# A change to a kernel

A Trainium2 kernel in raw Bass. Each change is traced through the code before it is run; then its result is given, and at the end why.

## The inputs

From the reference program:

~~~python
kernel_name = 'mk_dlrm_tower_d1_rec_r8_151c11'
~~~

The reference program's inputs, by name, type and shape:

~~~text
r_dense_t: float32 [512, 256]
ids: int32 [512, 26]
tbl_0: float32 [12500, 64]
tbl_1: float32 [1000, 64]
tbl_2: float32 [12500, 64]
tbl_3: float32 [1000, 64]
tbl_4: float32 [1000, 64]
tbl_5: float32 [125000, 64]
tbl_6: float32 [125000, 64]
tbl_7: float32 [12500, 64]
tbl_8: float32 [125000, 64]
tbl_9: float32 [12500, 64]
tbl_10: float32 [1000, 64]
tbl_11: float32 [1250, 64]
tbl_12: float32 [1000, 64]
tbl_13: float32 [12500, 64]
tbl_14: float32 [1250, 64]
tbl_15: float32 [1000, 64]
tbl_16: float32 [12500, 64]
tbl_17: float32 [1000, 64]
tbl_18: float32 [1250, 64]
tbl_19: float32 [1000, 64]
tbl_20: float32 [1000, 64]
tbl_21: float32 [1000, 64]
tbl_22: float32 [1000, 64]
tbl_23: float32 [12500, 64]
tbl_24: float32 [12500, 64]
tbl_25: float32 [1000, 64]
W_top1: float32 [768, 512]
b_top1: float32 [512]
W_top2: float32 [512, 256]
b_top2: float32 [256]
W_top3: float32 [256, 1]
L0_rec_Wd: float32 [128, 256]
L0_rec_gd: float32 [128]
L0_rec_bd: float32 [128]
L0_rec_Ws: float32 [128, 64]
L0_rec_gs: float32 [128]
L0_rec_bs: float32 [128]
L0_rec_Wsi: float32 [32, 26]
L0_rec_gsi: float32 [32]
L0_rec_bsi: float32 [32]
L0_rec_Wl: float32 [512, 528]
L0_rec_gl: float32 [512]
L0_rec_bl: float32 [512]
~~~

## The kernel

This version passes the check below. Parts that the changes do not touch are left out, as marked.

~~~python
from contextlib import ExitStack
import numpy as np
import concourse.bass as bass
from concourse import mybir
VOCAB = [12500, 1000, 12500, 1000, 1000, 125000, 125000, 12500, 125000, 12500, 1000, 1250, 1000,
         12500, 1250, 1000, 12500, 1000, 1250, 1000, 1000, 1000, 1000, 12500, 12500, 1000]
B, NF, D, E, PJ = 512, len(VOCAB), 64, 128, 32
DENSE, UO, USED, H1, H2 = 256, 512, 384, 512, 256
P = 128
NBLK = B // P
HALF = P // 2
NPAIR = HALF * NF // P
US = 512 // PJ
UNITS = HALF // US
NU = NBLK * UNITS
NCOL = PJ + 2
QG = PJ // 4
G8 = 8
NL = 5
ZA = 3 * QG * G8
ZF = NCOL * G8
SPAN = 6
EPS = 1e-5
COLS = [("lbq", NL), ("lgq", NL), ("lbp", NL), ("lgp", NL), ("lh", NL), ("bp", 1), ("gp", 1), ("bs", 1), ("gd", 1), ("bd", 1),
        ("gl", USED // P), ("bl", USED // P), ("b1", H1 // P), ("b2", H2 // P), ("w3", H2 // P)]
def chunk_samples(c):
    return (P * c) // NF, (P * c + P - 1) // NF
def last_pair(m):
    return (US * NF * (m + 1) - 1) // P
def unit_pairs(m):
    return range(last_pair(m - 1) + 1 if m else 0, last_pair(m) + 1)
def pairs_of_rows():
    k = np.arange(P)
    low = [8 * r for r in range(3)]
    p = np.where(k < 64, k // 2, np.where(k < 112, 8 + (k - 64) // 2, 16 + (k - 112) // 2))
    r = np.where(k < 64, 0, np.where(k < 112, 1, 2))
    q = np.array(low)[r][:, None] + 4 * (k % 2)[:, None] + np.arange(4)
    first = np.concatenate([np.repeat(p[:, None], 4, axis=1), (16 + k // 8)[:, None]], axis=1)
    second = np.concatenate([q, (24 + k % 8)[:, None]], axis=1)
    return first, second
def build(nc, tables, index, consts, small, ws_t, gs_row, wsi_rows, dense_t, wd_t, wl, wlx, w1, w2, out):
    F32, I32 = mybir.dt.float32, mybir.dt.int32
    ALU, ACT, AX = mybir.AluOpType, mybir.ActivationFunctionType, mybir.AxisListType
    with ExitStack() as ctx:
        def sb(name, shape, dt=F32):
            return ctx.enter_context(nc.sbuf_tensor(name, shape, dt))
        def sem(name):
            return ctx.enter_context(nc.semaphore(name))
        def bank(name):
            return ctx.enter_context(nc.psum_tensor(name, [P, 512], F32))
        zscr = nc.dram_tensor("zscr", (2, 4, UNITS, P, QG * G8), F32, kind="Internal").ap()
        zscr9 = nc.dram_tensor("zscr9", (2, UNITS, P, 2 * G8), F32, kind="Internal").ap()
# ... lines 53 to 59 left out
        dense_sb = sb("dense_sb", [P, DENSE // P, B])
# ... lines 61 to 63 left out
        w1_sb = sb("w1_sb", [P, (USED + DENSE) // P, H1])
# ... lines 65 to 68 left out
        col = {}
# ... lines 70 to 83 left out
        bias = sb("bias", [P, PJ])
# ... lines 85 to 94 left out
        w1g = sb("w1g", [P, USED // P, H1])
        b1p = sb("b1p", [P, H1 // P])
# ... lines 97 to 116 left out
        T = sb("T", [P, 2, 2, HALF, NCOL])
# ... lines 118 to 122 left out
        uss = sb("uss", [P, 1])
        usd = sb("usd", [P, 1])
        urs = sb("urs", [P, 1])
        un = sb("un", [P, USED])
        znT = sb("znT", [P, USED // P, P])
        h1 = sb("h1", [P, H1 // P, P])
        h2 = sb("h2", [P, H2 // P, P])
        ysb = sb("ysb", [1, B])
        pA = [bank("pA0"), bank("pA1")]
        pV = [bank("pV0"), bank("pV1")]
        pT = [bank("pT0"), bank("pT1")]
        pZ, pU = bank("pZ"), bank("pU")
        def upper_bank(k):
            return pA[0] if k == NBLK - 1 else pU
        def turn_bank(k):
            return {NBLK - 1: pA[1], NBLK - 2: pV[0]}.get(k, pU)
        def hidden_part(k, m):
            if k == NBLK - 1:
                return (pT[1], pV[1], pU, pZ)[m][:, 0:P]
            return (pT[0] if k == NBLK - 2 else pU)[:, P * m:P * (m + 1)]
        def hidden2_part(k, m):
            if k == NBLK - 1:
                return (pA[1], pT[0])[m][:, 0:P]
            return (pV[0] if k == NBLK - 2 else pU)[:, P * m:P * (m + 1)]
        def answer_bank(k):
            return {NBLK - 1: pA[0], NBLK - 2: pV[0]}.get(k, pU)
        ld_index, ld_const, ld_cols, ld_ws, ld_gs, ld_wsi = map(
            sem, ["ld_index", "ld_const", "ld_cols", "ld_ws", "ld_gs", "ld_wsi"])
        ld_dense, ld_wd, ld_wlx, ld_w1, ld_w2 = map(sem, ["ld_dense", "ld_wd", "ld_wlx", "ld_w1", "ld_w2"])
        ld_wl = [sem(f"ld_wl{i}") for i in range(NL)]
        idx_ready, fills_ready, wsc_ready, wsic_ready, wexp_ready = map(
            sem, ["idx_ready", "fills_ready", "wsc_ready", "wsic_ready", "wexp_ready"])
        wt_done, wt_sb, gm_done, gbd_ready = map(sem, ["wt_done", "wt_sb", "gm_done", "gbd_ready"])
        x_done, x_var, x_std, x_norm = map(sem, ["x_done", "x_var", "x_std", "x_norm"])
        xT_done, xT_sb, xsum_done, xsum_sb = map(sem, ["xT_done", "xT_sb", "xsum_done", "xsum_sb"])
        bias_done, bias_sb, beye_ready, wb_done, wb_sb, wrow_done, w9_ready, w_ready, wlm_sum, gg_ready, w9_sum, w9_mean, w9c_ready = map(
            sem, ["bias_done", "bias_sb", "beye_ready", "wb_done", "wb_sb", "wrow_done", "w9_ready", "w_ready", "wlm_sum", "gg_ready", "w9_sum", "w9_mean", "w9c_ready"])
        w1_ready, b1_done, b1_ready = map(sem, ["w1_ready", "b1_done", "b1_ready"])
        gathered = [sem(f"gathered{i}") for i in range(NU)]
        r_done, r_sb, g_done, e_mul, e_sum, e_var, e_std, e_rs, s_sb = map(
            sem, ["r_done", "r_sb", "g_done", "e_mul", "e_sum", "e_var", "e_std", "e_rs", "s_sb"])
        v_done, v_sb, y_done, t1_sb, t_sq, t_var, t_std, t_rs, t_sb, xcol_sb, xrow_sb = map(
            sem, ["v_done", "v_sb", "y_done", "t1_sb", "t_sq", "t_var", "t_std", "t_rs", "t_sb", "xcol_sb", "xrow_sb"])
        z_done, zs_sb, zr_sb = map(sem, ["z_done", "zs_sb", "zr_sb"])
        zw = [sem("zw0"), sem("zw1")]
        u_done, u_sq, u_std, u_rs, u_sb = map(sem, ["u_done", "u_sq", "u_std", "u_rs", "u_sb"])
        zT_done, zT_sb, h1_done, h1_sb, h2_done, h2_sb, o_done, o_sb, out_done = map(
            sem, ["zT_done", "zT_sb", "h1_done", "h1_sb", "h2_done", "h2_sb", "o_done", "o_sb", "out_done"])
        setup = sem("setup")
        block = ctx.enter_context(nc.Block())
        LAST = NBLK - 1
        U0, U1, MLP, TOP, ANS = UNITS + 3, UNITS + 4, UNITS + 5, UNITS + 6, UNITS + 7
        READS = 12
        def unit_rows(n):
            k, m = divmod(n, UNITS)
            pairs = unit_pairs(m)
            return NPAIR * k + pairs[0], len(pairs)
        def block_at(step, lag):
            k, m = divmod(step - lag, UNITS)
            return k if m == 0 and 0 <= k < LAST - 1 else None
        def tile_T(n):
            k, m = divmod(n, UNITS)
            return T[:, k % 2, :, US * m:US * (m + 1), :]
        def ahead(k):
            return UNITS - 2 if k == LAST else UNITS - 1
        def products(queue, k, units):
            a, z = 4 * units[0], 4 * (units[-1] + 1)
            for r, row, p, count in [(0, 0, 0, 64), (1, 64, 8, 48), (2, 112, 16, 16)]:
                src = zscr[k % 2, r].rearrange("m (s p) (h f) -> (p h) (m s) f", p=PJ, h=2)
                queue.dma_start(zr[row:row + count, a:z], src[2 * p:2 * p + count, a:z]).then_inc(zr_sb, 16)
        def singles(queue, k, units):
            a, z = 4 * units[0], 4 * (units[-1] + 1)
            src = zscr[k % 2, 3].rearrange("m (s p) (i g) -> (p i) (m s) g", p=PJ, g=G8)
            queue.dma_start(zr4[:, a:z], src[16 * QG:, a:z]).then_inc(zr_sb, 16)
            for r in range(2):
                src = zscr9[k % 2].rearrange("m (s p) (q g) -> q p (m s) g", p=PJ, q=2)
                queue.dma_start(z9[PJ * r:PJ * (r + 1), a:z], src[r][:, a:z]).then_inc(zr_sb, 16)
        @block.sync
        def _(sp):
            for dst, src, done in [(idx_in[:], index, ld_index), (ws_sb[:], ws_t, ld_ws), (const[:], consts, ld_const),
                                   (wsi_sb[:], wsi_rows, ld_wsi), (gs_sb[:], gs_row, ld_gs), (cols[:], small, ld_cols),
                                   (wd_sb[:], wd_t, ld_wd), (dense_sb[:], dense_t, ld_dense), (wlx_sb[:], wlx, ld_wlx)]:
                sp.dma_start(dst, src).then_inc(done, 16)
            for j in range(NL):
                if j % 2 == 0:
                    sp.wait_ge(r_done, 1 + j // 2)
                sp.dma_start(wl_sb[:, j, :], wl[:, j, :]).then_inc(ld_wl[j], 16)
            for c in range((USED + DENSE) // P):
                if c % 3 == 0:
                    sp.wait_ge(r_done, 4 + c // 3)
                first = P * c if P * c < USED else P * c + UO - USED
                sp.dma_start(w1_sb[:, c, :], w1[first:first + P, :]).then_inc(ld_w1, 16)
            sp.dma_start(w2_sb[:], w2.rearrange("(c p) n -> p c n", p=P)).then_inc(ld_w2, 16)
            for n in range(NU):
                k, m = divmod(n, UNITS)
                if m == 0 and k >= 2:
                    sp.wait_ge(zr_sb, 16 * READS * (k - 1))
                sp.wait_ge(zs_sb, n + 1)
                sp.dma_start(zscr[k % 2, :, m].rearrange("r p f -> p r f"),
                             zs[:, n % 2, 0:4 * QG * G8].rearrange("p (r f) -> p r f", r=4)).then_inc(zw[n % 2], 16)
                sp.dma_start(zscr9[k % 2, m], zs[:, n % 2, 4 * QG * G8:]).then_inc(zw[n % 2], 16)
                if m == ahead(k) - 1:
                    sp.wait_ge(zw[n % 2], 32 * (n // 2 + 1))
                    sp.wait_ge(zw[(n - 1) % 2], 32 * ((n - 1) // 2 + 1))
                    if k:
                        sp.wait_ge(u_done, k)
                    products(sp, k, range(0, m + 1))
                    singles(sp, k, range(0, m + 1))
                if m == UNITS - 1:
                    sp.wait_ge(zw[n % 2], 32 * (n // 2 + 1))
                    sp.wait_ge(zw[(n - 1) % 2], 32 * ((n - 1) // 2 + 1))
                    products(sp, k, range(ahead(k), UNITS))
                    if k < LAST:
                        singles(sp, k, range(ahead(k), UNITS))
            sp.wait_ge(o_sb, NBLK)
            sp.dma_start(out, ysb[:]).then_inc(out_done, 16)
            sp.wait_ge(out_done, 16)
        @block.gpsimd
        def _(pool):
            pool.wait_ge(idx_ready, 1)
            for n in range(NU):
                first, count = unit_rows(n)
                for j in range(first, first + count):
                    for h in range(2):
                        pool.indirect_dma_start(
                            out=rows[:, j, h * D:(h + 1) * D], out_offset=None, in_=tables,
                            in_offset=bass.IndirectOffsetOnAxis(ap=idx[:, 2 * j + h:2 * j + h + 1], axis=0),
                        ).then_inc(gathered[n], 16)
        @block.tensor
        def _(pe):
            mm = nc.tensor.matmul
            NK = (USED + DENSE) // P
            def transposes(n):
                first, count = unit_rows(n)
                if n >= 2:
                    pe.wait_ge(e_mul, n - 1)
                pe.wait_ge(gathered[n], 32 * count)
                for j in range(count):
                    got = nc.tensor.transpose(pA[n % 2][:, P * j:P * (j + 1)], rows[:, first + j, :], ident)
                got.then_inc(r_done, 1)
            def gram(n):
                _, count = unit_rows(n)
                pe.wait_ge(r_sb, n + 1)
                for j in range(count):
                    got = mm(pA[n % 2][:, P * j:P * (j + 1)], rowsT[:, n % 2, j, :], gbd[:], start=True, stop=True)
                got.then_inc(g_done, 1)
# ... lines 269 to 284 left out
            def embed(n):
                pe.wait_ge(v_sb, n + 1)
                for h in range(2):
                    if n:
                        pe.wait_ge(t1_sb, 2 * (n - 1) + h + 1)
                    mm(pT[h][:], wscg[D * h:D * (h + 1), :], vsb[D * h:D * (h + 1), n % 2, :],
                       start=True, stop=True).then_inc(y_done, 1)
            def interact(n):
                k = n // UNITS
                t = tile_T(n)
                pe.wait_ge(t_sb, 2 * (n + 1))
                pe.wait_ge(xcol_sb, k + 1)
                if n:
                    pe.wait_ge(zs_sb, n)
                for g in range(G8):
                    for s in range(4):
                        h, i = s // 2, 2 * g + s % 2
                        got = mm(pZ[PJ * s:PJ * (s + 1), NCOL * g:NCOL * (g + 1)], t[:, h, i, 0:PJ], t[:, h, i, :],
                                 start=True, stop=True)
                got.then_inc(z_done, 1)
            def upper(k, part):
                if part[0] == 0:
                    if k and k != LAST:
                        pe.wait_ge(o_sb, k)
                    pe.wait_ge(zr_sb, 16 * READS * (k + 1))
                    pe.wait_ge(xrow_sb, k + 1)
                    if k == 0:
                        pe.wait_ge(w_ready, NL)
                        pe.wait_ge(w9c_ready, 1)
                for j in part:
                    if j < 4:
                        mm(upper_bank(k)[:], zr[:].rearrange("p a (g j) -> p (a g) j", j=4)[:, :, j], wg[:, j, :],
                           start=j == 0, stop=False)
                    elif j == 4:
                        mm(upper_bank(k)[:], zr4[:].rearrange("p a g -> p (a g)"), wg[:, j, :], start=False, stop=False)
                    else:
                        mm(upper_bank(k)[:], z9[:].rearrange("p a g -> p (a g)"), w9c[:],
                           start=False, stop=True).then_inc(u_done, 1)
            def turn(k):
                pe.wait_ge(u_sb, k + 1)
                for c in range(USED // P):
                    got = nc.tensor.transpose(turn_bank(k)[:, P * c:P * (c + 1)], un[:, P * c:P * (c + 1)], ident)
                got.then_inc(zT_done, 1)
            def hidden1_dense(k):
                if k < LAST - 1:
                    pe.wait_ge(zT_sb, k + 1)
                else:
                    pe.wait_ge(t1_sb, 2 * NU)
                if k == LAST:
                    pe.wait_ge(zs_sb, NU)
                    pe.wait_ge(u_sb, LAST)
                if k == 0:
                    pe.wait_ge(w1_ready, 1)
                for c in range(USED // P, NK):
                    for m in range(H1 // P):
                        mm(hidden_part(k, m), w1_sb[:, c, P * m:P * (m + 1)], dense_sb[:, c - USED // P, P * k:P * (k + 1)],
                           start=c == USED // P and (m == 0 or k == LAST), stop=False, skip_group_check=True)
            def hidden1(k):
                pe.wait_ge(zT_sb, k + 1)
                if k == LAST:
                    for m in range(H1 // P):
                        for c in range(USED // P):
                            got = mm(hidden_part(k, m), w1g[:, c, P * m:P * (m + 1)], znT[:, c, :],
                                     start=False, stop=c == USED // P - 1, skip_group_check=True)
                        got.then_inc(h1_done, 1)
                else:
                    for c in range(USED // P):
                        for m in range(H1 // P):
                            got = mm(hidden_part(k, m), w1g[:, c, P * m:P * (m + 1)], znT[:, c, :],
                                     start=False, stop=c == USED // P - 1, skip_group_check=True)
                            if c == USED // P - 1:
                                got.then_inc(h1_done, 1)
            def hidden2(k):
                if k == 0:
                    pe.wait_ge(ld_w2, 16)
                for m in range(H2 // P):
                    for c in range(H1 // P):
                        if m == 0 and (c == 0 or k == LAST):
                            pe.wait_ge(h1_sb, H1 // P * k + (c + 1 if k == LAST else H1 // P))
                        got = mm(hidden2_part(k, m), w2_sb[:, c, P * m:P * (m + 1)], h1[:, c, :],
                                 start=c == 0, stop=c == H1 // P - 1)
                    got.then_inc(h2_done, 1)
            def answer(k):
                for c in range(H2 // P):
                    if c == 0 or k == LAST:
                        pe.wait_ge(h2_sb, H2 // P * k + (c + 1 if k == LAST else H2 // P))
                    got = mm(answer_bank(k)[0:1, 0:P], col["w3"][:, c:c + 1], h2[:, c, :], start=c == 0, stop=c == H2 // P - 1)
                got.then_inc(o_done, 1)
            def x_turned():
                pe.wait_ge(x_norm, 1)
                pe.wait_ge(bias_sb, 1)
                for b in range(NBLK):
                    got = nc.tensor.transpose(pZ[:, P * b:P * (b + 1)], xn[:, b, :], ident)
                got.then_inc(xT_done, 1)
            def x_sums():
                pe.wait_ge(xT_sb, 1)
                mm(pU[64:65, :], ones[:, 0:1], xT[:], start=True, stop=True).then_inc(xsum_done, 1)
            def s_rows(part):
                if part[0] == 0:
                    pe.wait_ge(beye_ready, 1)
                    pe.wait_ge(xsum_sb, 1)
                for j in part:
                    pe.wait_ge(ld_wl[j], 16)
                    got = mm(pU[32:64, :], beye[:, 1, j, :], wl_sb[:, j, :], start=j == 0, stop=j == NL - 1)
                if part[-1] == NL - 1:
                    got.then_inc(wb_done, 1)
            def single_rows():
                pe.wait_ge(ld_wlx, 16)
                pe.wait_ge(wb_sb, 1)
                mm(pU[64:65, :], col["bp"][0:32, :], wlx_sb[:], start=True, stop=True)
                mm(pU[96:97, :], bp64[32:64, :], wbraw[32:64, :], start=True, stop=True).then_inc(wrow_done, 1)
            def hidden_bias():
                pe.wait_ge(ld_w1, 16 * NK)
                pe.wait_ge(w9_ready, 1)
                for m in range(H1 // P):
                    for c in range(USED // P):
                        got = mm(pU[:, m:m + 1], w1_sb[:, c, P * m:P * (m + 1)], col["bl"][:, c:c + 1],
                                 start=c == 0, stop=c == USED // P - 1)
                got.then_inc(b1_done, 1)
            pe.wait_ge(ld_const, 16)
            pe.wait_ge(wsc_ready, 1)
            nc.tensor.transpose(pA[0][:, 0:P], wsc[:], ident).then_inc(wt_done, 1)
            pe.wait_ge(wsic_ready, 1)
            pe.wait_ge(fills_ready, 1)
            mm(pZ[:, 0:PJ], ones[0:NF, :], wsic[0:NF, 0, :], start=True, stop=True).then_inc(bias_done, 1)
            pe.wait_ge(wt_sb, 1)
            mm(pA[1][:, 0:D], wsce[:], wsce[:, 0:D], start=True, stop=True).then_inc(gm_done, 1)
            pe.wait_ge(ld_dense, 16)
            pe.wait_ge(ld_wd, 16)
# ... lines 414 to 419 left out
            for n in range(NU + 1):
                if n < NU:
                    transposes(n)
                if n:
                    if n == 1:
                        pe.wait_ge(wexp_ready, 1)
                    mix(n - 1)
                if n < NU:
                    gram(n)
                if n == 0:
                    x_turned()
                if n == NU:
                    upper(LAST - 1, [2])
                if n:
                    embed(n - 1)
                if n == 0:
                    x_sums()
                if (k := block_at(n, MLP)) is not None:
                    turn(k)
                if (k := block_at(n, ANS)) is not None:
                    answer(k)
                if n >= 2:
                    interact(n - 2)
                if n == 3:
                    s_rows(range(0, 3))
                if n == 4:
                    s_rows(range(3, NL))
                if n == 5:
                    single_rows()
                if n == 6:
                    hidden_bias()
                if (k := block_at(n, TOP)) is not None:
                    hidden2(k)
                if (k := block_at(n, U0)) is not None:
                    upper(k, [0, 1, 2])
                if (k := block_at(n, U1)) is not None:
                    upper(k, [3, 4, 5])
                if (k := block_at(n, MLP)) is not None:
                    hidden1_dense(k)
                    hidden1(k)
                if n == NU - 1:
                    upper(LAST - 1, [0, 1])
                if n == NU:
                    upper(LAST - 1, [3, 4, 5])
            interact(NU - 1)
            hidden1_dense(LAST - 1)
            turn(LAST - 1)
            hidden1_dense(LAST)
            hidden1(LAST - 1)
            upper(LAST, range(0, NL + 1))
            hidden2(LAST - 1)
            turn(LAST)
            answer(LAST - 1)
            hidden1(LAST)
            hidden2(LAST)
            answer(LAST)
        @block.scalar
        def _(act):
            a = nc.scalar
            def turned_rows(n):
                _, count = unit_rows(n)
                if n >= 2:
                    act.wait_ge(g_done, n - 1)
                act.wait_ge(r_done, n + 1)
                a.copy(rowsT[:, n % 2, 0:count, :],
                       pA[n % 2][:, 0:P * count].rearrange("p (j r) -> p j r", r=P)).then_inc(r_sb, 1)
            def row_deviation(n):
                _, count = unit_rows(n)
                act.wait_ge(e_var, n + 1)
                a.activation(esd[:, 0:2 * count], evar[:, 1, 0:2 * count], ACT.Sqrt, bias=eps[:], scale=1.0).then_inc(e_std, 1)
            def mixed(n):
                if n >= 2:
                    act.wait_ge(y_done, 2 * (n - 1))
                act.wait_ge(v_done, n + 1)
                a.copy(vsb[:, n % 2, :], pV[n % 2][:]).then_inc(v_sb, 1)
            def squares(n):
                for h in range(2):
                    act.wait_ge(t1_sb, 2 * n + h + 1)
                    a.activation(t2[:, h], t1[:, n % 2, h], ACT.Square).then_inc(t_sq, 1)
            def deviations(n):
                for h in range(2):
                    act.wait_ge(t_var, 2 * n + h + 1)
                    a.activation(tsd[:, h], tss[:, h], ACT.Sqrt, bias=eps[:], scale=1.0 / PJ).then_inc(t_std, 1)
            def interactions(n):
                act.wait_ge(z_done, n + 1)
                if n >= 2:
                    act.wait_ge(zw[n % 2], 32 * (n // 2))
                got = pZ[:, 0:ZF].rearrange("p (g q) -> p g q", q=NCOL)
                a.copy(zs[:, n % 2, 0:ZA].rearrange("p (r g j) -> p g r j", g=G8, j=4),
                       got[:, :, 0:3 * QG].rearrange("p g (r j) -> p g r j", j=4))
                a.copy(zs[:, n % 2, ZA:].rearrange("p (q g) -> p g q", g=G8), got[:, :, 3 * QG:]).then_inc(zs_sb, 1)
            def x_columns(k):
                if k >= 2:
                    act.wait_ge(z_done, UNITS * (k - 1))
                for h in range(2):
                    src = xT[:, P * k:P * (k + 1)].rearrange("e (m h b g) -> e h m g b", m=UNITS, h=2, b=2)[:, h]
                    got = a.copy(T[:, k % 2, h, :, PJ].rearrange("e (m g b) -> e m g b", m=UNITS, b=2), src)
                got.then_inc(xcol_sb, 1)
            def x_row(k):
                if k:
                    act.wait_ge(u_done, k)
                a.copy(z9[64:65].rearrange("p a g -> p (a g)"), xsum[64:65, P * k:P * (k + 1)]).then_inc(xrow_sb, 1)
            def upper_norm(k):
                act.wait_ge(u_done, k + 1)
                a.activation(ujunk[:], upper_bank(k)[:], ACT.Square, accum_out=uss[:]).then_inc(u_sq, 1)
                act.wait_ge(u_sq, k + 1)
                a.activation(usd[:], uss[:], ACT.Sqrt, bias=eps[:], scale=1.0 / UO).then_inc(u_std, 1)
            def upper_scaled(k):
                act.wait_ge(u_rs, k + 1)
                if k:
                    act.wait_ge(zT_done, k)
                a.activation(un[:], upper_bank(k)[:, 0:USED], ACT.Copy, scale=urs[:]).then_inc(u_sb, 1)
            def upper_turned(k):
                act.wait_ge(zT_done, k + 1)
                if k:
                    act.wait_ge(h1_done, H1 // P * k)
                a.copy(znT[:], turn_bank(k)[:, 0:USED].rearrange("p (c n) -> p c n", n=P)).then_inc(zT_sb, 1)
            def relu1(k):
                if k == 0:
                    act.wait_ge(b1_ready, 1)
                for m in range(H1 // P):
                    if m == 0 or k == LAST:
                        act.wait_ge(h1_done, H1 // P * k + (m + 1 if k == LAST else H1 // P))
                    a.activation(h1[:, m, :], hidden_part(k, m), ACT.Relu, bias=b1p[:, m:m + 1]).then_inc(h1_sb, 1)
            def relu2(k):
                for m in range(H2 // P):
                    if m == 0 or k == LAST:
                        act.wait_ge(h2_done, H2 // P * k + (m + 1 if k == LAST else H2 // P))
                    a.activation(h2[:, m, :], hidden2_part(k, m), ACT.Relu, bias=col["b2"][:, m:m + 1]).then_inc(h2_sb, 1)
            def answered(k):
                act.wait_ge(o_done, k + 1)
                a.copy(ysb[0:1, P * k:P * (k + 1)], answer_bank(k)[0:1, 0:P]).then_inc(o_sb, 1)
            def weight_sums(part):
                for j in part:
                    act.wait_ge(ld_wl[j], 16)
                    if j >= 2:
                        act.wait_ge(wlm_sum, j - 1)
                    a.activation(wljunk[:, j % 2, :], wl_sb[:, j, :], ACT.Copy, accum_out=wlm[:, j:j + 1]).then_inc(wlm_sum, 1)
            def centred_weights(part):
                act.wait_ge(gg_ready, 1)
                for j in part:
                    a.activation(wg[:, j, :], wl_sb[:, j, :], ACT.Identity, bias=gg[:, 2, j:j + 1],
                                 scale=gg[:, 1, j:j + 1]).then_inc(w_ready, 1)
            def centred_rows():
                act.wait_ge(w9_ready, 1)
                act.wait_ge(wlm_sum, NL)
                a.activation(wljunk[:, 0, :], w9[:], ACT.Copy, accum_out=w9m[:, 0:1]).then_inc(w9_sum, 1)
                act.wait_ge(w9_sum, 1)
                a.activation(w9m[:, 1:2], w9m[:, 0:1], ACT.Copy, scale=-1.0 / UO).then_inc(w9_mean, 1)
                act.wait_ge(w9_mean, 1)
                a.activation(w9c[:], w9[:], ACT.Identity, bias=w9m[:, 1:2], scale=1.0).then_inc(w9c_ready, 1)
            act.wait_ge(fills_ready, 1)
            a.activation(esd[:, 0:1], eps[:], ACT.Sqrt)
            act.wait_ge(wt_done, 1)
            a.copy(wsce[:], pA[0][:, 0:P]).then_inc(wt_sb, 1)
            act.wait_ge(x_var, 1)
            a.activation(xsd[:], xmv[:, :, 1], ACT.Sqrt, bias=eps[:], scale=1.0).then_inc(x_std, 1)
            act.wait_ge(ld_cols, 16)
            for n in range(NU + 1):
                if n < NU:
                    turned_rows(n)
                if n == 0:
                    act.wait_ge(xT_done, 1)
                    a.activation(xT[:], pZ[:], ACT.Identity, bias=col["bd"], scale=col["gd"]).then_inc(xT_sb, 1)
                    act.wait_ge(xT_sb, 1)
                if n == UNITS * (n // UNITS) + 1 and n < NU:
                    x_columns(n // UNITS)
                if n:
                    mixed(n - 1)
                if (k := block_at(n, MLP)) is not None:
                    upper_scaled(k)
                if (k := block_at(n, TOP)) is not None:
                    relu1(k)
                if (k := block_at(n, ANS)) is not None:
                    relu2(k)
                if n < NU:
                    row_deviation(n)
                if n == 0:
                    act.wait_ge(xsum_done, 1)
                    a.copy(xsum[64:65, :], pU[64:65, :]).then_inc(xsum_sb, 1)
                    act.wait_ge(xsum_sb, 1)
                if n:
                    squares(n - 1)
                if (k := block_at(n, MLP)) is not None:
                    upper_turned(k)
                if (k := block_at(n, ANS)) is not None:
                    answered(k)
                if n >= 2:
                    interactions(n - 2)
                if n in (1, 2, 3):
                    weight_sums(range(2 * n - 2, min(2 * n, NL)))
                if n in (5, 6):
                    centred_weights(range(3 * n - 15, min(3 * n - 12, NL)))
                if n == 6:
                    centred_rows()
                if (k := block_at(n, U0)) is not None:
                    x_row(k)
                if n == NU - 1:
                    x_row(LAST - 1)
                if n:
                    deviations(n - 1)
                if (k := block_at(n, U1)) is not None:
                    upper_norm(k)
            upper_norm(LAST - 1)
            upper_scaled(LAST - 1)
            interactions(NU - 1)
            x_row(LAST)
            upper_turned(LAST - 1)
            act.wait_ge(zw[(NU - 1) % 2], 32 * ((NU - 1) // 2 + 1))
            act.wait_ge(zw[NU % 2], 32 * ((NU - 2) // 2 + 1))
            singles(act, LAST, range(ahead(LAST), UNITS))
            relu1(LAST - 1)
# ... lines 632 to 640 left out
        def _(dve):
            v = nc.vector
            n_setup = [0]
            def then(ins):
                n_setup[0] += 1
                ins.then_inc(setup, 1)
                dve.wait_ge(setup, n_setup[0])
            def row_variance(n):
                first, count = unit_rows(n)
                dve.wait_ge(g_done, n + 1)
                v.tensor_tensor(prod[:, 0:count, :], pA[n % 2][:, 0:P * count].rearrange("p (j r) -> p j r", r=P),
                                rows[:, first:first + count, :], ALU.mult).then_inc(e_mul, 1)
                dve.wait_ge(e_mul, n + 1)
                v.tensor_reduce(out=evar[:, 0, 0:2 * count], in_=prod[:, 0:count, :].rearrange("p j (h d) -> p (j h) d", d=D),
                                op=ALU.add, axis=AX.X).then_inc(e_sum, 1)
                dve.wait_ge(e_sum, n + 1)
                v.tensor_scalar(evar[:, 1, 0:2 * count], evar[:, 0, 0:2 * count], 0.0, None, ALU.max).then_inc(e_var, 1)
            def scaled_rows(n):
                first, count = unit_rows(n)
                dve.wait_ge(e_std, n + 1)
                v.reciprocal(ers[:, 0:2 * count], esd[:, 0:2 * count]).then_inc(e_rs, 1)
                dve.wait_ge(e_rs, n + 1)
                if n >= 2:
                    dve.wait_ge(v_done, n - 1)
                v.tensor_tensor(srow[:, n % 2, 0:count, :].rearrange("p j (h d) -> p (j h) d", d=D),
                                rows[:, first:first + count, :].rearrange("p j (h d) -> p (j h) d", d=D),
                                ers[:, 0:2 * count].unsqueeze(2).to_broadcast([P, 2 * count, D]), ALU.mult).then_inc(s_sb, 1)
            def biased(n):
                if n >= 2:
                    dve.wait_ge(t_sb, 2 * (n - 1))
                for h in range(2):
                    dve.wait_ge(y_done, 2 * n + h + 1)
                    v.tensor_tensor(t1[:, n % 2, h], pT[h][:].rearrange("p (a b) -> p a b", b=PJ),
                                    bias[:].unsqueeze(1).to_broadcast([P, US, PJ]), ALU.add).then_inc(t1_sb, 1)
            def variances(n):
                for h in range(2):
                    dve.wait_ge(t_sq, 2 * n + h + 1)
                    v.tensor_reduce(out=tss[:, h], in_=t2[:, h], op=ALU.add, axis=AX.X).then_inc(t_var, 1)
            def normalised(n):
                if n >= 2 * UNITS:
                    dve.wait_ge(z_done, n - 2 * UNITS + 1)
                for h in range(2):
                    dve.wait_ge(t_std, 2 * n + h + 1)
                    v.reciprocal(trs[:, h], tsd[:, h]).then_inc(t_rs, 1)
                    dve.wait_ge(t_rs, 2 * n + h + 1)
                    v.tensor_tensor(tile_T(n)[:, h, :, 0:PJ], t1[:, n % 2, h],
                                    trs[:, h].unsqueeze(2).to_broadcast([P, US, PJ]), ALU.mult).then_inc(t_sb, 1)
            def upper_inverse(k):
                dve.wait_ge(u_std, k + 1)
                v.reciprocal(urs[:], usd[:]).then_inc(u_rs, 1)
            def columns():
                dve.wait_ge(ld_cols, 16)
                dve.wait_ge(bias_done, 1)
                v.tensor_scalar(bias[:], pZ[:, 0:PJ], col["bs"], None, ALU.mult).then_inc(bias_sb, 1)
                for j in range(NL):
                    got = v.tensor_scalar(beye[:, 0, j, :], picks[:, 0, j, :], col["lbq"][:, j:j + 1], None, ALU.mult)
# ... lines 697 to 703 left out
                v.tensor_scalar(bp64[:], col["bp"], float(E) / 2, None, ALU.mult)
            def s_rows():
                dve.wait_ge(wb_done, 1)
                v.tensor_copy(wbraw[32:64, :], pU[32:64, :]).then_inc(wb_sb, 1)
                v.tensor_scalar(w9[32:64, :], pU[32:64, :], col["gp"][32:64, :], None, ALU.mult)
                dve.wait_ge(ld_wlx, 16)
                v.tensor_scalar(w9[0:32, :], wlx_sb[:], col["gp"][0:32, :], None, ALU.mult)
            def weight_means():
                dve.wait_ge(wlm_sum, NL)
                v.scalar_tensor_tensor(out=gg[:, 2, :], in0=wlm[:], scalar=-1.0 / UO, in1=gg[:, 1, :],
                                       op0=ALU.mult, op1=ALU.mult).then_inc(gg_ready, 1)
            def single_rows():
                dve.wait_ge(wrow_done, 1)
                v.tensor_copy(w9[64:65, :], pU[64:65, :])
                v.tensor_copy(w9[96:97, :], pU[96:97, :]).then_inc(w9_ready, 1)
            def hidden_weights():
                dve.wait_ge(ld_w1, 16 * ((USED + DENSE) // P))
                for c in range(USED // P):
                    got = v.tensor_scalar(w1g[:, c, :], w1_sb[:, c, :], col["gl"][:, c:c + 1], None, ALU.mult)
                got.then_inc(w1_ready, 1)
            def hidden_bias():
                dve.wait_ge(b1_done, 1)
                v.tensor_tensor(b1p[:], pU[:, 0:H1 // P], col["b1"], ALU.add).then_inc(b1_ready, 1)
            v.memset(eps[:], EPS)
            v.memset(ones[:], 1.0).then_inc(fills_ready, 1)
            dve.wait_ge(ld_index, 16)
            v.tensor_tensor(idx[:], idx_in[:, 0, :], idx_in[:, 1, :], ALU.add).then_inc(idx_ready, 1)
            dve.wait_ge(ld_ws, 16)
            then(v.tensor_reduce(out=wsm[:, 0:1], in_=ws_sb[:], op=ALU.add, axis=AX.X))
            then(v.tensor_scalar(wsm[:, 1:2], wsm[:, 0:1], 1.0 / E, None, ALU.mult))
            n_setup[0] += 1
# ... lines 735 to 769 left out
            for b in range(NBLK):
                got = v.tensor_scalar(xn[:, b, :], pU[:, E * b:E * (b + 1)], xmv[:, b, 0:1], xrs[:, b:b + 1],
                                      ALU.subtract, ALU.mult)
            got.then_inc(x_norm, 1)
            for n in range(NU + 1):
                if n < NU:
                    row_variance(n)
                if (k := block_at(n, MLP)) is not None:
                    upper_inverse(k)
                if n:
                    biased(n - 1)
                if n < NU:
                    scaled_rows(n)
                if n:
                    variances(n - 1)
                    normalised(n - 1)
                if n == 4:
                    weight_means()
                    s_rows()
                if n == 5:
                    single_rows()
                if n == 6:
                    hidden_weights()
                    hidden_bias()
            upper_inverse(LAST - 1)
            upper_inverse(LAST)
def layout(inputs):
    a = {k: np.asarray(v) for k, v in inputs.items()}
    tables = np.concatenate([a[f"tbl_{f}"] for f in range(NF)], axis=0)
    first_row = np.concatenate([[0], np.cumsum(VOCAB)[:-1]]).astype(np.int32)
    r = np.arange(P * NPAIR)
    t, n = r // NF, r % NF
    half = np.arange(2)[:, None]
    sample = 2 * US * (t // US) + G8 * (2 * half + t % 2) + t % US // 2
    ids = a["ids"].reshape(NBLK, P, NF)[:, sample, n[None, :]].reshape(NBLK, 2, NPAIR, P)
    ids = ids.transpose(3, 0, 2, 1).reshape(P, NBLK * NPAIR * 2)
    offs = np.broadcast_to(first_row[n].reshape(NPAIR, P).T[:, None, :, None],
                           (P, NBLK, NPAIR, 2)).reshape(P, NBLK * NPAIR * 2)
    index = np.stack([ids, offs], axis=1).astype(np.int32)
    mask = np.zeros((P, NPAIR, SPAN), np.float32)
    for c in range(NPAIR):
        for p in range(P):
            mask[p, c, (P * c + p) // NF - chunk_samples(c)[0]] = 1.0
    lp, lq = pairs_of_rows()
    across = (lp // QG != lq // QG).astype(np.float32)
    picks = np.stack([np.eye(PJ, dtype=np.float32)[lp], np.eye(PJ, dtype=np.float32)[lq] * across[:, :, None]], axis=1)
    consts = np.concatenate([np.eye(P, dtype=np.float32), mask.reshape(P, -1), picks.reshape(P, -1)], axis=1)
    gsi, bsi = a["L0_rec_gsi"], a["L0_rec_bsi"]
    parts = {
        "lbq": bsi[lq], "lgq": gsi[lq], "lbp": bsi[lp], "lgp": gsi[lp], "lh": 0.5 + 0.5 * across,
        "bp": np.tile(bsi, 4)[:, None], "gp": np.tile(gsi, 4)[:, None],
        "bs": a["L0_rec_bs"][:, None],
        "gd": a["L0_rec_gd"][:, None], "bd": a["L0_rec_bd"][:, None],
        "gl": a["L0_rec_gl"][:USED].reshape(-1, P).T, "bl": a["L0_rec_bl"][:USED].reshape(-1, P).T,
        "b1": a["b_top1"].reshape(-1, P).T, "b2": a["b_top2"].reshape(-1, P).T,
        "w3": a["W_top3"].reshape(-1, P).T,
    }
    small = np.concatenate([parts[name] for name, _ in COLS], axis=1)
    ws_t = np.tile(a["L0_rec_Ws"].T, (2, 1))
    gs_row = np.broadcast_to(a["L0_rec_gs"][None, :], (P, E))
    wsi_rows = a["L0_rec_Wsi"].T[n].reshape(NPAIR, P, PJ).transpose(1, 0, 2)
    dense_t = a["r_dense_t"].T.reshape(DENSE // P, P, B).transpose(1, 0, 2)
    wd_t = a["L0_rec_Wd"].T.reshape(DENSE // P, P, E).transpose(1, 0, 2)
    pair = np.full((PJ, PJ), PJ * (PJ + 1) // 2)
    for p in range(PJ):
        for q in range(p):
            pair[p, q] = pair[q, p] = (p + 1) * p // 2 + q + 1
    wl_t = np.concatenate([a["L0_rec_Wl"].T, np.zeros((1, UO), np.float32)], axis=0)
    wl = wl_t[pair[lp, lq]]
    wlx = wl_t[[(p + 1) * p // 2 for p in range(PJ)]]
    return {"tables": tables, "index": index, "consts": consts, "small": small, "ws_t": ws_t, "gs_row": gs_row,
            "wsi_rows": wsi_rows, "dense_t": dense_t, "wd_t": wd_t, "wl": wl, "wlx": wlx,
            "w1": a["W_top1"], "w2": a["W_top2"]}
def kernel(**inputs):
# ... lines 844 to 847 left out
    for name, a in layout(inputs).items():
        a = np.ascontiguousarray(a)
        arrays[f"in_{name}"] = a
        args.append(nc.dram_tensor(f"in_{name}", a.shape, mybir.dt.from_np(a.dtype), kind="ExternalInput").ap())
    out = nc.dram_tensor("out_y", (B, 1), mybir.dt.float32, kind="ExternalOutput").ap()
# ... lines 853 to 855 left out
~~~

## The check

Each version is built for the chip and then run in the instruction-level simulator with its race detector on. The run must end, and the outputs must be finite and agree with the reference within bounds. A version can fail by a data race, a semaphore race, a deadlock, NaN or inf, wrong values, a read of memory that it has not written, or a refusal by the build. The simulator fills memory that was never written with NaN and refuses most reads of bytes that still belong to an earlier tile.

## Change 1, to the kernel above

~~~diff
--- before.py
+++ after.py
@@ -126,6 +126,9 @@
         un = sb("un", [P, USED])
         znT = sb("znT", [P, USED // P, P])
         h1 = sb("h1", [P, H1 // P, P])
+        hd = sb("hd", [P, NBLK - 1, H1])
+        hs = sb("hs", [P, H1])
+        b1d = sb("b1d", [P, H1 // P])
         h2 = sb("h2", [P, H2 // P, P])
         ysb = sb("ysb", [1, B])
         pA = [bank("pA0"), bank("pA1")]
@@ -157,7 +160,8 @@
         xT_done, xT_sb, xsum_done, xsum_sb = map(sem, ["xT_done", "xT_sb", "xsum_done", "xsum_sb"])
         bias_done, bias_sb, beye_ready, wb_done, wb_sb, wrow_done, w9_ready, w_ready, wlm_sum, gg_ready, w9_sum, w9_mean, w9c_ready = map(
             sem, ["bias_done", "bias_sb", "beye_ready", "wb_done", "wb_sb", "wrow_done", "w9_ready", "w_ready", "wlm_sum", "gg_ready", "w9_sum", "w9_mean", "w9c_ready"])
-        w1_ready, b1_done, b1_ready = map(sem, ["w1_ready", "b1_done", "b1_ready"])
+        w1_ready, b1_done, b1_sb, b1_ready, hd_done, hd_sb, hs_sb = map(
+            sem, ["w1_ready", "b1_done", "b1_sb", "b1_ready", "hd_done", "hd_sb", "hs_sb"])
         gathered = [sem(f"gathered{i}") for i in range(NU)]
         r_done, r_sb, g_done, e_mul, e_sum, e_var, e_std, e_rs, s_sb = map(
             sem, ["r_done", "r_sb", "g_done", "e_mul", "e_sum", "e_var", "e_std", "e_rs", "s_sb"])
@@ -204,12 +208,12 @@
                                    (wd_sb[:], wd_t, ld_wd), (dense_sb[:], dense_t, ld_dense), (wlx_sb[:], wlx, ld_wlx)]:
                 sp.dma_start(dst, src).then_inc(done, 16)
             for j in range(NL):
-                if j % 2 == 0:
-                    sp.wait_ge(r_done, 1 + j // 2)
+                if j % 3 == 0:
+                    sp.wait_ge(r_done, 1 + j // 3)
                 sp.dma_start(wl_sb[:, j, :], wl[:, j, :]).then_inc(ld_wl[j], 16)
             for c in range((USED + DENSE) // P):
                 if c % 3 == 0:
-                    sp.wait_ge(r_done, 4 + c // 3)
+                    sp.wait_ge(r_done, 3 + c // 3)
                 first = P * c if P * c < USED else P * c + UO - USED
                 sp.dma_start(w1_sb[:, c, :], w1[first:first + P, :]).then_inc(ld_w1, 16)
             sp.dma_start(w2_sb[:], w2.rearrange("(c p) n -> p c n", p=P)).then_inc(ld_w2, 16)
@@ -296,6 +300,8 @@
                 pe.wait_ge(xcol_sb, k + 1)
                 if n:
                     pe.wait_ge(zs_sb, n)
+                if n == 4:
+                    pe.wait_ge(b1_sb, 1)
                 for g in range(G8):
                     for s in range(4):
                         h, i = s // 2, 2 * g + s % 2
@@ -309,6 +315,7 @@
                     pe.wait_ge(zr_sb, 16 * READS * (k + 1))
                     pe.wait_ge(xrow_sb, k + 1)
                     if k == 0:
+                        pe.wait_ge(hd_sb, NBLK - 1)
                         pe.wait_ge(w_ready, NL)
                         pe.wait_ge(w9c_ready, 1)
                 for j in part:
@@ -325,35 +332,37 @@
                 for c in range(USED // P):
                     got = nc.tensor.transpose(turn_bank(k)[:, P * c:P * (c + 1)], un[:, P * c:P * (c + 1)], ident)
                 got.then_inc(zT_done, 1)
-            def hidden1_dense(k):
-                if k < LAST - 1:
-                    pe.wait_ge(zT_sb, k + 1)
+            def dense_part(k):
+                if k == 0:
+                    pe.wait_ge(ld_w1, 16 * NK)
+                    pe.wait_ge(w9_ready, 1)
                 else:
-                    pe.wait_ge(t1_sb, 2 * NU)
-                if k == LAST:
-                    pe.wait_ge(zs_sb, NU)
-                    pe.wait_ge(u_sb, LAST)
+                    pe.wait_ge(hd_sb, k)
+                for m in range(H1 // P):
+                    for c in range(USED // P, NK):
+                        got = mm(pU[:, P * m:P * (m + 1)], w1_sb[:, c, P * m:P * (m + 1)],
+                                 dense_sb[:, c - USED // P, P * k:P * (k + 1)], start=c == USED // P, stop=c == NK - 1)
+                got.then_inc(hd_done, 1)
+            def dense_last():
+                pe.wait_ge(t1_sb, 2 * NU)
+                pe.wait_ge(zs_sb, NU)
+                pe.wait_ge(u_sb, LAST)
+                for m in range(H1 // P):
+                    for c in range(USED // P, NK):
+                        mm(hidden_part(LAST, m), w1_sb[:, c, P * m:P * (m + 1)],
+                           dense_sb[:, c - USED // P, P * LAST:P * (LAST + 1)],
+                           start=c == USED // P, stop=False, skip_group_check=True)
+            def hidden1(k):
+                pe.wait_ge(zT_sb, k + 1)
                 if k == 0:
                     pe.wait_ge(w1_ready, 1)
-                for c in range(USED // P, NK):
-                    for m in range(H1 // P):
-                        mm(hidden_part(k, m), w1_sb[:, c, P * m:P * (m + 1)], dense_sb[:, c - USED // P, P * k:P * (k + 1)],
-                           start=c == USED // P and (m == 0 or k == LAST), stop=False, skip_group_check=True)
-            def hidden1(k):
-                pe.wait_ge(zT_sb, k + 1)
-                if k == LAST:
-                    for m in range(H1 // P):
-                        for c in range(USED // P):
-                            got = mm(hidden_part(k, m), w1g[:, c, P * m:P * (m + 1)], znT[:, c, :],
-                                     start=False, stop=c == USED // P - 1, skip_group_check=True)
-                        got.then_inc(h1_done, 1)
-                else:
+                if k == LAST - 1:
+                    pe.wait_ge(t1_sb, 2 * NU)
+                for m in range(H1 // P):
                     for c in range(USED // P):
-                        for m in range(H1 // P):
-                            got = mm(hidden_part(k, m), w1g[:, c, P * m:P * (m + 1)], znT[:, c, :],
-                                     start=False, stop=c == USED // P - 1, skip_group_check=True)
-                            if c == USED // P - 1:
-                                got.then_inc(h1_done, 1)
+                        got = mm(hidden_part(k, m), w1g[:, c, P * m:P * (m + 1)], znT[:, c, :],
+                                 start=c == 0 and k != LAST, stop=c == USED // P - 1, skip_group_check=k == LAST)
+                    got.then_inc(h1_done, 1)
             def hidden2(k):
                 if k == 0:
                     pe.wait_ge(ld_w2, 16)
@@ -395,10 +404,9 @@
                 mm(pU[96:97, :], bp64[32:64, :], wbraw[32:64, :], start=True, stop=True).then_inc(wrow_done, 1)
             def hidden_bias():
                 pe.wait_ge(ld_w1, 16 * NK)
-                pe.wait_ge(w9_ready, 1)
                 for m in range(H1 // P):
                     for c in range(USED // P):
-                        got = mm(pU[:, m:m + 1], w1_sb[:, c, P * m:P * (m + 1)], col["bl"][:, c:c + 1],
+                        got = mm(pZ[:, ZF + m:ZF + m + 1], w1_sb[:, c, P * m:P * (m + 1)], col["bl"][:, c:c + 1],
                                  start=c == 0, stop=c == USED // P - 1)
                 got.then_inc(b1_done, 1)
             pe.wait_ge(ld_const, 16)
@@ -428,6 +436,8 @@
                     gram(n)
                 if n == 0:
                     x_turned()
+                if n == 7:
+                    dense_part(2)
                 if n == NU:
                     upper(LAST - 1, [2])
                 if n:
@@ -438,16 +448,21 @@
                     turn(k)
                 if (k := block_at(n, ANS)) is not None:
                     answer(k)
+                if n == 5:
+                    pe.wait_ge(zs_sb, n - 2)
+                    hidden_bias()
                 if n >= 2:
                     interact(n - 2)
+                if n == 2:
+                    s_rows(range(0, 3))
                 if n == 3:
-                    s_rows(range(0, 3))
+                    s_rows(range(3, NL))
                 if n == 4:
-                    s_rows(range(3, NL))
+                    single_rows()
                 if n == 5:
-                    single_rows()
+                    dense_part(0)
                 if n == 6:
-                    hidden_bias()
+                    dense_part(1)
                 if (k := block_at(n, TOP)) is not None:
                     hidden2(k)
                 if (k := block_at(n, U0)) is not None:
@@ -455,16 +470,14 @@
                 if (k := block_at(n, U1)) is not None:
                     upper(k, [3, 4, 5])
                 if (k := block_at(n, MLP)) is not None:
-                    hidden1_dense(k)
                     hidden1(k)
                 if n == NU - 1:
                     upper(LAST - 1, [0, 1])
                 if n == NU:
                     upper(LAST - 1, [3, 4, 5])
             interact(NU - 1)
-            hidden1_dense(LAST - 1)
             turn(LAST - 1)
-            hidden1_dense(LAST)
+            dense_last()
             hidden1(LAST - 1)
             upper(LAST, range(0, NL + 1))
             hidden2(LAST - 1)
@@ -534,13 +547,23 @@
                 if k:
                     act.wait_ge(h1_done, H1 // P * k)
                 a.copy(znT[:], turn_bank(k)[:, 0:USED].rearrange("p (c n) -> p c n", n=P)).then_inc(zT_sb, 1)
+            def dense_kept(k):
+                act.wait_ge(hd_done, k + 1)
+                a.copy(hd[:, k, :], pU[:]).then_inc(hd_sb, 1)
+            def bias_kept():
+                act.wait_ge(b1_done, 1)
+                a.copy(b1d[:], pZ[:, ZF:ZF + H1 // P]).then_inc(b1_sb, 1)
             def relu1(k):
                 if k == 0:
                     act.wait_ge(b1_ready, 1)
                 for m in range(H1 // P):
-                    if m == 0 or k == LAST:
-                        act.wait_ge(h1_done, H1 // P * k + (m + 1 if k == LAST else H1 // P))
-                    a.activation(h1[:, m, :], hidden_part(k, m), ACT.Relu, bias=b1p[:, m:m + 1]).then_inc(h1_sb, 1)
+                    if k == LAST:
+                        act.wait_ge(h1_done, H1 // P * k + m + 1)
+                        got = hidden_part(k, m)
+                    else:
+                        act.wait_ge(hs_sb, k + 1)
+                        got = hs[:, P * m:P * (m + 1)]
+                    a.activation(h1[:, m, :], got, ACT.Relu, bias=b1p[:, m:m + 1]).then_inc(h1_sb, 1)
             def relu2(k):
                 for m in range(H2 // P):
                     if m == 0 or k == LAST:
@@ -586,6 +609,8 @@
                     x_columns(n // UNITS)
                 if n:
                     mixed(n - 1)
+                if n in (6, 7):
+                    dense_kept(n - 6)
                 if (k := block_at(n, MLP)) is not None:
                     upper_scaled(k)
                 if (k := block_at(n, TOP)) is not None:
@@ -606,15 +631,19 @@
                     answered(k)
                 if n >= 2:
                     interactions(n - 2)
-                if n in (1, 2, 3):
-                    weight_sums(range(2 * n - 2, min(2 * n, NL)))
-                if n in (5, 6):
-                    centred_weights(range(3 * n - 15, min(3 * n - 12, NL)))
-                if n == 6:
+                if n == 5:
+                    bias_kept()
+                if n in (1, 2):
+                    weight_sums(range(3 * n - 3, min(3 * n, NL)))
+                if n in (4, 5):
+                    centred_weights(range(3 * n - 12, min(3 * n - 9, NL)))
+                if n == 5:
                     centred_rows()
-                if (k := block_at(n, U0)) is not None:
+                if n == 7:
+                    dense_kept(2)
+                if (k := block_at(n, U0 - 1)) is not None:
                     x_row(k)
-                if n == NU - 1:
+                if n == NU - 2:
                     x_row(LAST - 1)
                 if n:
                     deviations(n - 1)
@@ -722,8 +751,14 @@
                     got = v.tensor_scalar(w1g[:, c, :], w1_sb[:, c, :], col["gl"][:, c:c + 1], None, ALU.mult)
                 got.then_inc(w1_ready, 1)
             def hidden_bias():
-                dve.wait_ge(b1_done, 1)
-                v.tensor_tensor(b1p[:], pU[:, 0:H1 // P], col["b1"], ALU.add).then_inc(b1_ready, 1)
+                dve.wait_ge(b1_sb, 1)
+                v.tensor_tensor(b1p[:], b1d[:], col["b1"], ALU.add).then_inc(b1_ready, 1)
+            def hidden_sum(k):
+                dve.wait_ge(h1_done, H1 // P * (k + 1))
+                if k:
+                    dve.wait_ge(h1_sb, H1 // P * k)
+                src = pT[0][:] if k == LAST - 1 else pU[:]
+                v.tensor_tensor(hs[:], src, hd[:, k, :], ALU.add).then_inc(hs_sb, 1)
             v.memset(eps[:], EPS)
             v.memset(ones[:], 1.0).then_inc(fills_ready, 1)
             dve.wait_ge(ld_index, 16)
@@ -776,6 +811,8 @@
                     row_variance(n)
                 if (k := block_at(n, MLP)) is not None:
                     upper_inverse(k)
+                if (k := block_at(n, TOP)) is not None:
+                    hidden_sum(k)
                 if n:
                     biased(n - 1)
                 if n < NU:
@@ -783,15 +820,17 @@
                 if n:
                     variances(n - 1)
                     normalised(n - 1)
-                if n == 4:
+                if n == 3:
                     weight_means()
                     s_rows()
+                if n == 4:
+                    single_rows()
                 if n == 5:
-                    single_rows()
+                    hidden_weights()
                 if n == 6:
-                    hidden_weights()
                     hidden_bias()
             upper_inverse(LAST - 1)
+            hidden_sum(LAST - 1)
             upper_inverse(LAST)
 def layout(inputs):
     a = {k: np.asarray(v) for k, v in inputs.items()}
~~~

### Trace

1. Hunks in order.
 - New SBUF `hd` [128,3,512], `hs` [128,512], `b1d` [128,4]; new semaphores `b1_sb`, `hd_done`, `hd_sb`, `hs_sb`.
 - SP: the `wl` and `w1` loads wait for smaller `r_done` values.
 - PE `interact(4)` waits `b1_sb`; `upper(0)` waits `hd_sb` 3.
 - `hidden1_dense` is split into `dense_part(0..2)` (bank pU) and `dense_last` (pT[1], pV[1], pU, pZ); `hidden1` starts its own groups for k<3.
 - `hidden_bias` moves to pZ columns ZF..ZF+3.
 - The PE loop reorders `s_rows`, `single_rows`, `hidden_bias`, `dense_part`.
 - ACT adds `dense_kept` and `bias_kept`; `relu1` reads `hs`; `weight_sums`, `centred_*`, `x_row` move earlier.
 - DVE adds `hidden_sum`; `b1p` comes from `b1d`; setup pieces move one trip earlier.

2. Constants: NBLK=4, UNITS=4, NU=16, LAST=3, ZF=34*8=272. U0..ANS are 7..11. `block_at` gives k=0,1 only: upper at n=7/8 and 11/12, MLP at 9 and 13, TOP at 10 and 14, ANS at 11 and 15.

3. Space and names. New bytes per partition: 6144+2048+16 = 8208. Many allocations are left out, so no total is formed; the visible large ones (T 34816, w1_sb 10240) are far below 208 KiB. Visible semaphores number roughly 110 of the 256 on the core, of which some are reserved.

4. SP waits. `wl` waits `r_done` 1 at j=0 and 2 at j=3; `w1` waits 3 at c=0 and 4 at c=3. `transposes(3)` reaches 4, so `ld_w1` 80 is reachable before PE trip 5. Closed.

5. Setup moved earlier: does any engine wait ahead of its producer? ACT `weight_sums` covers 0..2 at n=1 and 3..4 at n=2, giving `wlm_sum` 5. DVE n=3 `weight_means` needs that, then `s_rows` needs `wb_done`, from PE n=3 after `interact(1)`. That needs `t_sb` 4 (DVE n=2) and `zs_sb` 1 (ACT n=2). PE n=4 `single_rows` needs `wb_sb` (DVE n=3); its `interact(2)` needs `t_sb` 6, from `normalised(2)`, which stands before `s_rows` in DVE n=3. DVE n=4 then takes `wrow_done` and gives `w9_ready`. ACT n=4 and 5 take `gg_ready`, and ACT n=5 takes `w9_ready`. Every edge points forward, so there is no cycle.

6. `hidden_bias` lost its `w9_ready` wait. It reads `col["bl"]`. `x_turned` already waited `bias_sb`, which DVE raises after `ld_cols`, so the column is loaded. It also waits `ld_w1` 80.

7. Does pZ collide? PE n=5 waits `zs_sb` 3, so `interactions(2)` has finished reading. `hidden_bias` writes columns 272..275, and `interact(3)` then writes 0..271. Its starts clear bits over the bank; the Trainium skill's PSUM page says only bits are cleared and unwritten data stays readable. The four bias groups are complete by then. ACT n=5 runs `interactions(3)` (waits `z_done` 4) and then `bias_kept`, so PE is finished with pZ when it reads. `interact(4)` waits `b1_sb` 1 and `zs_sb` 4 before the next write. No overlap is left.

8. `dense_part` in pU, with its former tenants. Part 0 at n=5 waits `w9_ready`, raised by DVE after its copies of pU rows 64 and 96 and its earlier read of 32..63. ACT's `xsum` read ended before `xsum_sb`, waited in `s_rows`. Part 1 (n=6) waits `hd_sb` 1, part 2 (n=7) `hd_sb` 2, and `upper(0)` `hd_sb` 3. Each write therefore follows ACT's copy of the previous contents.

9. Deadlock among these? ACT n=6 `dense_kept(0)` stands after `mixed(5)`, which needs PE n=6 `mix(5)`, before `dense_part(1)`. ACT n=7 `dense_kept(1)` follows `turned_rows(7)` and `mixed(6)`, whose PE sources precede `dense_part(2)`. `dense_kept(2)` follows `interactions(5)`, needing `interact(5)` at PE n=7, before `upper(0)`. Between them ACT's `squares(6)` needs `embed(6)`, after `dense_part(2)` but before `upper(0)`. All resolve.

10. `hidden1(0)` at n=9 waits `zT_sb` 1 and writes pU in four finished groups, 128 columns each, with `start` at c=0. `h1_done` becomes 4. DVE n=10 `hidden_sum(0)` waits 4 and reads pU and `hd[:,0]`. Is `hd` ordered for DVE? PE waited `hd_sb` 3 before raising `h1_done`, so yes. ACT `relu1(0)` waits `hs_sb` 1; PE `hidden2(0)`, which overwrites pU, waits `h1_sb` 4. So PE writes only after DVE's read.
 Order on DVE n=10: `row_variance(10)` needs `gram(10)`, which needs ACT `turned_rows(10)`, before `relu1(0)`. No cycle.

11. WAR on `hs`: `hidden_sum(1)` waits `h1_sb` 4 and `hidden_sum(2)` waits 8, each after all reads of the previous block. WAR on `h1`: `relu1(1)` follows `hidden1(1)` at n=13, after `hidden2(0)` at n=10; ACT itself also saw its `h2_done` in `relu2(0)`.

12. Tail. PE: `interact(15)`, `turn(2)`, `dense_last`, `hidden1(2)`, `upper(3)`, `hidden2(2)`. `dense_last` keeps the removed waits: `t1_sb` 32 for pT[1], `zs_sb` 16 for pZ, `u_sb` 3 for pU; pV[1] is covered by `v_sb` 16 in `embed(15)`. Nothing between it and `hidden1(3)` starts a group in those four banks, so the accumulation survives.
 `hidden1(2)` goes to pT[0], and `hidden_sum(2)` picks `pT[0]` for k==2. It waits `h1_done` 12, raised before PE reaches `upper(3)`. ACT `upper_turned(2)` stands before `relu1(2)`, so `zT_sb` 3 is not held up. `upper_inverse(3)` after `hidden_sum(2)` needs only `upper(3)`, which does not depend on it. `hidden2(3)` overwrites pT[0] after `h1_sb` 13 or more, hence after `hs_sb` 3. ACT lines 632 to 640 are unseen and unchanged.

13. `x_row` moved: k=0 at n=6, k=1 at n=10 waits `u_done` 1 (PE n=8), k=2 at n=14 waits `u_done` 2 (PE n=12). z9[64] is rewritten only after its reader. Closed.

14. Operands: `hidden_sum` has one PSUM and one SBUF input, within the one-PSUM-input limit of VectorE on the Trainium skill's PSUM page. Values: relu(w1g·zn + dense + b1p), the same sum as before in another order.

15. Weighing: no fault was found. The riskiest access is `bias_kept` sharing pZ with `interact`, closed by `pe.wait_ge(b1_sb, 1)` at n==4 and the `zs_sb` wait before `hidden_bias`. The forecast is a pass; the remaining doubt lies in the unformed space total.

Verdict before the run: it passes the check (chance of passing: 88 in 100).

### Result

The version passed the check. It also gave the right result on a Trainium2 chip.

## Why change 1 passed

A near version failed with a data race:

~~~text
PsumBankConflict: PSUM bank conflict (core 0): Activation READ(pZ) and the earlier PE WRITE(pZ) both use PSUM bank 6, partitions 0-31, and nothing orders them: the earlier instruction is PE instruction #236 and engine Activation is only synchronized with PE instructions through #223.
Prior Instruction I-817 :  PE Matmult out=[dt.float32@pZ_set+102:[[512, 32], [1, 34]]] in=[dt.float32@T_set+1836:[[8704, 128], [1, 34]], dt.float32@T_set+1836:[[8704, 128], [1, 32]]] start_tensor_calc=True stop_tensor_calc=True tile_size=(128, 32) tile_position=(0, 0) 
[cut]
~~~

From that version to this one:

~~~diff
--- before.py
+++ after.py
@@ -301,4 +301,6 @@
                 if n:
                     pe.wait_ge(zs_sb, n)
+                if n == 4:
+                    pe.wait_ge(b1_sb, 1)
                 for g in range(G8):
                     for s in range(4):
@@ -628,8 +630,8 @@
                 if (k := block_at(n, ANS)) is not None:
                     answered(k)
+                if n >= 2:
+                    interactions(n - 2)
                 if n == 5:
                     bias_kept()
-                if n >= 2:
-                    interactions(n - 2)
                 if n in (1, 2):
                     weight_sums(range(3 * n - 3, min(3 * n, NL)))
~~~

The tight spot is bank `pZ`. `hidden_bias` puts its four columns at `ZF`, beside the columns of `interact`, and PE at n=5 goes from `hidden_bias()` into `interact(3)`. The Trainium skill's PSUM page says any two engines on one bank and quadrant collide, even on disjoint columns; the checker holds to the same bank rule.

In the near version `bias_kept()` stands before `interactions(n - 2)` and waits only for `b1_done`. Its read can then meet `interact(3)`. The message fits. The output offset +102 is 3·34, so g=3; the operand offset 1836 is 54·34, so sample slot 54 = 48+6, unit 3. Activation is synchronized through PE #223 and the write is #236, thirteen later. The matmul with g=3, s=0 is the thirteenth of `interact`, so #223 is likely the last `hidden_bias` matmul.

Here `interactions(3)` runs first and waits `z_done` 4, so every write of `interact(3)` is complete before `a.copy(b1d[:], pZ[:, ZF:ZF + H1 // P])`. The next writer, `interact(4)`, stands on PE behind `gram(6)`, which waits `r_sb` 7; ACT raises that in `turned_rows(6)`, behind `bias_kept` in its in-order queue. That side is therefore ordered already, and `pe.wait_ge(b1_sb, 1)` under `if n == 4:` only states it directly. A version with only one of the two edits was not run.

The trace in hindsight. The forecast was right. Step 7 decided it: it puts `interactions(3)` (`z_done` 4) ahead of `bias_kept` and finds `interact(4)` behind `b1_sb` 1, the two sides where the near version differs. Step 15's summary leaves out the first, the only one that the message bears on. One clause is false, in step 12: "needs only `upper(3)`". `upper_inverse(3)` waits `u_std` 4, which ACT's `upper_norm(3)` raises; its call is not among the printed lines. No cycle follows, since `hidden_sum(2)` precedes `upper_inverse(3)` on DVE. The result settles the open space total of step 3 and the ACT tail left out in step 12. The recounted numbers hold: 8208 bytes, 109 visible semaphores, `ld_w1` 80.

To carry over. When a small result is parked in spare columns of a PSUM bank and quadrant another loop keeps writing, check the copy-out on another engine against the write before it and the write after it: the copy must wait for the first, and the second must wait for the copy, disjoint columns or not.
